# A change to a kernel

A Trainium2 kernel in raw Bass for eight cores. Each change is traced through the code before it is run; then its result is given, and at the end why.

## The inputs

From the reference program:

~~~python
kernel_name = 'mk_macaron_d1_jaxref_r8_aea259'
_drawn_inputs = setup_inputs
def setup_inputs(seed: int=0):
    np.random.seed(seed)
    _w = jnp.asarray
    def _L0_attn_setup():
        import jax, jax.numpy as jnp
        import numpy as np
        NUM_HEADS = 16
        key = jax.random.key(seed)
        ks = jax.random.split(key, 11)
        B, S, D = (4, 128, 128)
        M = 128
        hd = D // NUM_HEADS
        s = 0.02
        return {'x': jax.random.normal(ks[0], (B, S, D), jnp.float32), 'Wq': jax.random.normal(ks[1], (D, D), jnp.float32) * s, 'bq': jax.random.normal(ks[2], (D,), jnp.float32) * s, 'Wk': jax.random.normal(ks[3], (D, D), jnp.float32) * s, 'bk': jax.random.normal(ks[4], (D,), jnp.float32) * s, 'Wv': jax.random.normal(ks[5], (D, D), jnp.float32) * s, 'bv': jax.random.normal(ks[6], (D,), jnp.float32) * s, 'Wo': jax.random.normal(ks[7], (D, D), jnp.float32) * s, 'bo': jax.random.normal(ks[8], (D,), jnp.float32) * s, 'rel_k': jax.random.normal(ks[9], (2 * M + 1, hd), jnp.float32), 'rel_v': jax.random.normal(ks[10], (2 * M + 1, hd), jnp.float32)}
    _L0_attn_in = _L0_attn_setup()
    def _L0_ffn_setup():
        import jax, jax.numpy as jnp
        import numpy as np
        HIDDEN = 128
        INTER = 512
        key = jax.random.key(seed)
        k1, k2, k3, k4, k5 = jax.random.split(key, 5)
        hidden_states = jax.random.normal(k1, (4, 256, HIDDEN), dtype=jnp.float32)
        W1 = jax.random.normal(k2, (HIDDEN, INTER), dtype=jnp.float32) * (1.0 / np.sqrt(HIDDEN))
        b1 = jax.random.normal(k3, (INTER,), dtype=jnp.float32) * 0.02
        W2 = jax.random.normal(k4, (INTER, HIDDEN), dtype=jnp.float32) * (1.0 / np.sqrt(INTER))
        b2 = jax.random.normal(k5, (HIDDEN,), dtype=jnp.float32) * 0.02
        return {'hidden_states': hidden_states, 'W1': W1, 'b1': b1, 'W2': W2, 'b2': b2}
    _L0_ffn_in = _L0_ffn_setup()
    _d = {'L0_attn_x': _L0_attn_in['x'], 'L0_attn_Wq': _L0_attn_in['Wq'], 'L0_attn_bq': _L0_attn_in['bq'], 'L0_attn_Wk': _L0_attn_in['Wk'], 'L0_attn_bk': _L0_attn_in['bk'], 'L0_attn_Wv': _L0_attn_in['Wv'], 'L0_attn_bv': _L0_attn_in['bv'], 'L0_attn_Wo': _L0_attn_in['Wo'], 'L0_attn_bo': _L0_attn_in['bo'], 'L0_attn_rel_k': _L0_attn_in['rel_k'], 'L0_attn_rel_v': _L0_attn_in['rel_v'], 'L0_ffn_W1': _L0_ffn_in['W1'], 'L0_ffn_b1': _L0_ffn_in['b1'], 'L0_ffn_W2': _L0_ffn_in['W2'], 'L0_ffn_b2': _L0_ffn_in['b2']}
    _x0 = _d['L0_attn_x']
    _d['L0_attn_x'] = jax.random.normal(jax.random.fold_in(jax.random.key(seed), 1), (8, 512, 128), dtype=_x0.dtype)
    del _x0
    return _d
def setup_inputs(seed=0):
    import zlib
    import numpy as np
    out = dict(_drawn_inputs(seed))
    spreads = {}
    factors = {'L0_attn_Wq': 6.465,
     'L0_attn_bq': 8.0,
     'L0_attn_Wk': 8.0,
     'L0_attn_bk': 8.0,
     'L0_attn_Wv': 7.096,
     'L0_attn_bv': 8.0,
     'L0_attn_bo': 3.181,
     'L0_attn_rel_k': 5.117,
     'L0_ffn_b1': 5.104,
     'L0_ffn_b2': 3.433}
    for name, (base, spread) in spreads.items():
        noise = np.random.default_rng([zlib.crc32(name.encode()), seed]).standard_normal(out[name].shape)
        drawn = base * np.exp(spread * noise) if base else spread * noise
        out[name] = jnp.asarray(drawn.astype(out[name].dtype))
    for name, factor in factors.items():
        out[name] = (out[name] * factor).astype(out[name].dtype)
    return out
~~~

## The kernel

This version passes the check below. Parts that the changes do not touch are left out, as marked.

~~~python
from contextlib import ExitStack
import numpy as np
import concourse.bass as bass
from concourse import mybir
F32 = mybir.dt.float32
BF16 = mybir.dt.bfloat16
ALU = mybir.AluOpType
ACT = mybir.ActivationFunctionType
AX = mybir.AxisListType.X
CORES = 8
P = 128
S, D = 512, 128
H, HD = 16, 8
INTER = 512
REL = 128
NC = S // P
UQ = 32
UPG = P // UQ
UNITS = S // UQ
COLS = H * UQ
HALF_S = S // 2
EPS = 1e-5
SCALE = float(HD) ** -0.5
PAIRS = [(0, 0), (0, 1), (0, 2), (1, 0), (1, 1), (1, 2), (2, 0), (2, 1)]
PARTS = 3
NP = len(PAIRS)
Q_ROWS = [slice(0, 3), slice(3, 6), slice(6, 8)]
HALF = NP * HD
TR0, TRW = 512, 1024
NEARW = 2 * REL + 1
TV0 = 2 * P - 1
TVW = 3 * P
QUAD = 4
TILES = P // (QUAD * HD)
# ... lines 35 to 41 stand in the diff
def small_constants():
    p = np.arange(P)
    ident = np.eye(P, dtype=np.float32)
    part = np.zeros((P, PARTS), np.float32)
    part[p, [PAIRS[r % NP][1] for r in p]] = 1
    own = np.zeros((P, 2, QUAD), np.float32)
    own[p, p // 32 % 2, QUAD - 1 - (p % 32) // HD] = 1
    spread = np.zeros((P, 2, P), np.float32)
    gather = np.zeros((P, 2, P), np.float32)
    for h in range(H):
        quad, place, region = seat(h)
        for d in range(HD):
            spread[32 * quad + SUM_ROW + place, region, HD * h + d] = 1
            gather[32 * quad + HD * place + d, region, HD * h + d] = 1
    sel = np.zeros((P, 2, 3, 32), np.float32)
    for place in range(3):
        sel[p, p // HALF, place, HD * place + p % HD] = 1
    return np.ascontiguousarray(np.concatenate(
        [ident, part, own.reshape(P, -1), spread.reshape(P, -1), gather.reshape(P, -1), sel.reshape(P, -1)], axis=1))
def stack_constants():
    p, r = np.arange(P)[:, None], np.arange(P)[None, :]
    head, hp, pair = p % 32 // HD, r // HALF, np.array(PAIRS)[r % NP]
    same_d = p % HD == (r % HALF) // NP
    mats = [same_d & (head == 2 * al + hp) & (pair[:, :, 1] == i) for al in range(2) for i in range(PARTS)]
# ... lines 66 to 68 left out
CW = small_constants().shape[1]
# ... lines 70 to 73 left out
def build(nc, x, wqT, wkT, wvT, woT, bq, bk, bv, bo, relk_rows, relv, w1, b1, w2, b2, cst, stk, out):
    with ExitStack() as ctx:
        def sb(name, shape, dt=F32):
            return ctx.enter_context(nc.sbuf_tensor(name, shape, dt))
        def ps(name, shape):
            return ctx.enter_context(nc.psum_tensor(name, shape, F32))
        def sem(name):
            return ctx.enter_context(nc.semaphore(name))
        stack_q = nc.dram_tensor("stack_q", (3, H, HD, NP, S), BF16).ap()
        relv_ext = nc.dram_tensor("relv_ext", (2 * TV0 + 1, HD), F32).ap()
        w1_sb = sb("w1_sb", [P, INTER])
        w2_sb = sb("w2_sb", [P, NC, D])
# ... lines 86 to 94 stand in the diff
        own = cst_sb[:, C_OWN:C_SPREAD].rearrange("p (a b) -> p a b", a=2)
# ... lines 96 to 102 stand in the diff
        tv = sb("tv", [P, TVW * HD])
        x1 = sb("x1", [P, NC, D])
        xn3 = sb("xn3", [P, D])
        st4, mv4, rstd4 = sb("st4", [P, NC, 6]), sb("mv4", [P, NC, 2]), sb("rstd4", [P, NC])
        var4, var, minus_half = sb("var4", [P, NC]), sb("var", [P, 1]), sb("minus_half", [P, NC])
        st, mv, rstd = sb("st", [P, 6]), sb("mv", [P, 2]), sb("rstd", [P, 1])
        xn3T = sb("xn3T", [P, P])
        h3T = [sb(f"h3T{i}", [P, NC, P]) for i in range(2)]
        x2 = [sb(f"x2_{i}", [P, D]) for i in range(NC)]
        out_sb = [sb(f"out_sb{i}", [P, D]) for i in range(NC)]
        k2 = sb("k2", [P, H // 2, S], BF16)
        qh = sb("qh", [P, 2, H, P], BF16)
        qq = sb("qq", [P, 2, H, P], BF16)
        v_pad = sb("v_pad", [P, NC, H, 32])
        v_far = sb("v_far", [P, NC, H, 32])
        w = [sb(f"weights{i}", [P, NC, H, P]) for i in range(W_BUFS)]
        mtmp = sb("mtmp", [P, 2, H, UQ])
        mx = [sb(f"mx{i}", [P, COLS]) for i in range(2)]
        top = [sb(f"top{i}", [P, UPG]) for i in range(2)]
        mb = [sb(f"mb{i}", [P, COLS]) for i in range(2)]
        rown = sb("rown", [P, H, HALF])
        o_sb = sb("o_sb", [P, 2, P])
        rden, attT = sb("rden", [P, P]), sb("attT", [P, P])
        xn4 = [w[0][:, 0, NC * i:NC * i + NC, :] for i in range(2)]
        xnT = [w[0][:, 1, 0:NC, :].rearrange("p m t -> p (m t)"), xn2T[:]]
# ... lines 128 to 135 left out
        stk_f, qp, qe, qo, q_rest = room(2, [SEL_N * P // 2] + 3 * [PARTS * S // 2] + [S])
        stk_bf = stk_f.bitcast(BF16).rearrange("p (n r) -> p n r", n=SEL_N)
        kp, qp, qe, qo = (t.bitcast(BF16).rearrange("p (i s) -> p i s", i=PARTS) for t in (kp, qp, qe, qo))
        ps_s = ps("ps_s", [P, NC * COLS])
        ps_x = ps("ps_x", [P, 4 * 512])
        ps_m = ps_x[:, 0:512]
        ps_r = ps_x[:, 512:1024]
        def ps_o(G):
            return ps_x[:, 1024:1536] if G < NC - 1 else ps_s[:, 3 * COLS:4 * COLS]
        def post(G, i):
            if G == NC - 1:
                bank = (ps_s[:, 2 * COLS:3 * COLS], ps_s[:, 0:COLS], ps_s[:, COLS:2 * COLS], ps_m)[i]
                return bank[:, 0:P]
            return ps_x[:, 1536 + P * i:1536 + P * (i + 1)]
        x_loaded, cst_loaded, up_loaded, down_loaded = sem("x_loaded"), sem("cst_loaded"), sem("up_loaded"), sem("down_loaded")
        qkv_loaded, stk_loaded, relk_loaded = sem("qkv_loaded"), sem("stk_loaded"), sem("relk_loaded")
        ext_made, late_loaded, tv_loaded = sem("ext_made"), sem("late_loaded"), sem("tv_loaded")
        zeros_set, halves_set, zeroed, qeo_zeroed = sem("zeros_set"), sem("halves_set"), sem("zeroed"), sem("qeo_zeroed")
        ones_set, seats_set = sem("ones_set"), sem("seats_set")
        stats, var_made, rstds, xn_made = sem("stats"), sem("var_made"), sem("rstds"), sem("xn_made")
        transposed, xnT_made = sem("transposed"), sem("xnT_made")
        up_done, relu_done, down_done = sem("up_done"), sem("relu_done"), sem("down_done")
        half_made, xb_made, x1_made, x1_biased = sem("half_made"), sem("xb_made"), sem("x1_made"), sem("x1_biased")
        q_done, k_done, later_q_done, v_done = sem("q_done"), sem("k_done"), sem("later_q_done"), sem("v_done")
# ... lines 160 to 166 stand in the diff
        q_stored = sem("q_stored")
        q_ready = [sem(f"q_ready{g}") for g in range(NC)]
        scored, evacuated = sem("scored"), sem("evacuated")
        mtmp_made, maxed, max_known = sem("mtmp_made"), sem("maxed"), sem("max_known")
        max_turned, top_made, max_copied = sem("max_turned"), sem("top_made"), sem("max_copied")
        shifted, exped = sem("shifted"), sem("exped")
        rel_done = sem("rel_done")
        masked, w_read, o_done, o_copied = sem("masked"), sem("w_read"), sem("o_done"), sem("o_copied")
        compacted, rden_made, att_made = sem("compacted"), sem("rden_made"), sem("att_made")
        projected, x2_transposed = sem("projected"), sem("x2_transposed")
        x2_up_done, x2_down_done = sem("x2_up_done"), sem("x2_down_done")
        x2_made, x2_stats, x2_rstd, xn3_made = sem("x2_made"), sem("x2_stats"), sem("x2_rstd"), sem("xn3_made")
        x2_var, x2_biased = sem("x2_var"), sem("x2_biased")
        xn3T_made, h3_made, h3_last, fin_made = sem("xn3T_made"), sem("h3_made"), sem("h3_last"), sem("fin_made")
        out_stored = sem("out_stored")
        x_t = x.rearrange("(t p) d -> p t d", p=P)
        out_t = out.rearrange("(t p) d -> t p d", p=P)
        cst_loads = [(cst_sb[:, 0:C_SPREAD], cst[:, 0:C_SPREAD])]
        up_loads = [(w1_sb[:], w1), (b1_sb[:], b1)]
        relk_loads = [(relk_f, relk_rows)]
# ... lines 187 to 220 stand in the diff
                rows = slice(HALF * hp, HALF * hp + HALF)
                sp.dma_start(qh[rows, g % 2].rearrange("r (a hp) q -> r hp a q", hp=2)[:, hp],
                             stack_q[0].rearrange("(a hp) d c s -> hp (d c) a s", hp=2)[hp][:, :, q]
                             ).then_inc(q_ready[g], 16)
                sp.dma_start(qq[rows, g % 2], stack_q[1 + hp].rearrange("h d c s -> (d c) h s")[:, :, q]
                             ).then_inc(q_ready[g], 16)
        block = ctx.enter_context(nc.Block())
        @block.sync
        def _(sp):
            sp.dma_start(x_in, x_t).then_inc(x_loaded, 16)
            for loads, loaded in ((cst_loads, cst_loaded), (up_loads, up_loaded), (relk_loads, relk_loaded), (down_loads, down_loaded),
# ... lines 232 to 240 stand in the diff
            sp.dma_start(relv_ext[mid + NEARW:, :],
                         bass.AP(relv.tensor, 2 * REL * HD, [[0, mid], [1, HD]])).then_inc(ext_made, 16)
            sp.wait_ge(ext_made, 48)
            sp.dma_start(tv[:], bass.AP(relv_ext.tensor, 0, [[HD, P], [1, TVW * HD]])).then_inc(tv_loaded, 16)
            for n, cols in enumerate(LATER):
                for i, pairs in enumerate(Q_ROWS):
                    sp.wait_ge(even_odd[n], 2 * (i + 1))
                    for k, src in enumerate((qp, qe, qo)):
                        sp.dma_start(stack_q[k].rearrange("h d c s -> (h d) c s")[:, pairs, cols],
                                     src[:, i:i + 1, cols].to_broadcast([P, len(range(NP)[pairs]), cols.stop - cols.start])
                                     ).then_inc(q_stored, 16)
                if n == 0:
                    sp.wait_ge(q_stored, N_STORED)
                    load_queries(sp, 1)
            sp.wait_ge(q_stored, 2 * N_STORED)
            for g in range(2, NC):
                sp.wait_ge(scored, NC * UPG * (g - 1))
                load_queries(sp, g)
            for G in range(NC):
                sp.wait_ge(fin_made, G + 1)
                sp.dma_start(out_t[G], out_sb[G][:]).then_inc(out_stored, 16)
            sp.wait_ge(out_stored, 16 * NC)
        @block.tensor
        def _(pe):
            def transpose_half(i, hf):
                for m in (2 * hf, 2 * hf + 1):
                    pe.wait_ge(xn_made, NC * i + m + 1)
                    bank = ps_s[:, HALF_S * hf:HALF_S * hf + HALF_S] if i else ps_x[:, 512 * hf:512 * hf + HALF_S]
                    mm = pe.transpose(bank[:, P * (m % 2):P * (m % 2) + P], xn4[i][:, m, :], ident)
                mm.then_inc(transposed, 1)
            def warm(n, bank):
                for _ in range(n):
                    pe.matmul(bank, zeros[:, 0:P], zeros[:], start=True, stop=True)
            def stack_queries(i):
                pe.wait_ge(q_part[i], 1)
                for beta in range(4):
                    for b in range(4):
                        mm = pe.matmul(ps_x[:, 512 * b + P * beta:512 * b + P * beta + P],
                                       stk_bf[32 * b:32 * b + 32, SEL_R + PARTS * beta + i, :], qp[32 * b:32 * b + 32, i, 0:P],
                                       start=(i == 0 and beta == 0), stop=(i == PARTS - 1 and beta == 3), skip_group_check=True)
                if i == PARTS - 1:
                    mm.then_inc(q_stacked, 1)
            def stack_keys(hf):
                for i in range(PARTS):
                    pe.wait_ge(k_part[i], hf + 1)
                    for al in range(2):
                        for b in range(4):
                            mm = pe.matmul((ps_s, ps_x)[hf][:, 512 * b + HALF_S * al:512 * b + HALF_S * (al + 1)],
                                           stk_bf[32 * b:32 * b + 32, SEL_K + PARTS * al + i, :],
                                           kp[32 * b:32 * b + 32, i, HALF_S * hf:HALF_S * (hf + 1)],
# ... lines 291 to 309 stand in the diff
                if j == 0 and g > 0 and 0 in chunks:
                    pe.wait_ge(q_ready[g], 64)
                for c in chunks:
                    if c % 2 == 0:
                        at_least(pe, evacuated, 2 * t + c // 2 - 1)
                    bank = ps_s[:, COLS * c:COLS * c + COLS]
                    for a in range(H // 2):
                        pe.matmul(bank[:, 2 * UQ * a:2 * UQ * (a + 1)], k2[:, a, P * c:P * c + P],
                                  qh[:, g % 2, 2 * a:2 * a + 2, UQ * j:UQ * j + UQ],
                                  start=(a == 0), stop=False, skip_group_check=True)
                    if abs(c - g) <= 1:
                        cols = bank.rearrange("p (h q) -> p h q", h=H)
                        for q in range(0, UQ, 2):
                            j0 = P * (c - g) - UQ * j - q + TR0
                            mm = pe.matmul(cols[:, :, q:q + 2], tr[:, j0:j0 + P],
                                           qq[:, g % 2, :, UQ * j + q:UQ * j + q + 2],
                                           start=False, stop=(q == UQ - 2), skip_group_check=True)
                    else:
                        j0 = TRW - P if c > g else 0
                        mm = pe.matmul(bank, tr[:, j0:j0 + P], qq[:, g % 2, :, UQ * j:UQ * j + UQ],
                                       start=False, stop=True, skip_group_check=True)
                    mm.then_inc(scored, 1)
            def turn(u):
                pe.wait_ge(maxed, u + 1)
                at_least(pe, max_copied, u)
                for b in range(UPG):
                    mm = pe.transpose(ps_m[:, P * b:P * b + P], mx[u % 2][:, P * b:P * b + P], ident)
                mm.then_inc(max_turned, 1)
            def spread_max(u):
                pe.wait_ge(top_made, u + 1)
                for b in range(UPG):
                    mm = pe.transpose(ps_m[:, P * b:P * b + P], top[u % 2][:, b:b + 1].to_broadcast([P, P]), ident)
                mm.then_inc(max_known, 1)
            def values(G, chunks):
                first, last = CHUNK_HALVES[G][0][0], CHUNK_HALVES[G][1][-1]
                pe.wait_ge(exped, UPG * (G + 1) + (1 if G == NC - 1 and last in chunks else 0))
                if first in chunks:
# ... lines 347 to 350 left out
                    if G == 0:
                        for laid in v_laid:
                            pe.wait_ge(laid, 4)
                for c in chunks:
                    v = v_far if abs(c - G) > 1 else v_pad
                    for n, h in enumerate(BY_QUADRANT):
                        quad, _, region = seat(h)
                        mm = pe.matmul(ps_o(G)[32 * quad:32 * quad + 32, P * region:P * region + P], v[:, c, h, :],
                                       w[G % W_BUFS][:, c, h, :], start=(c == first and n < 4), stop=False,
                                       skip_group_check=True)
                if last in chunks:
                    mm.then_inc(w_read, 1)
            def relative(u):
                G, j = divmod(u, UPG)
# ... lines 365 to 370 stand in the diff
                    at_least(pe, masked, 2 * G)
                near = [c for c in range(NC) if abs(c - G) <= 1]
                for op in range(UQ // ROWQ * j, UQ // ROWQ * (j + 1)):
                    for c in near:
                        for jj in range(TILES):
                            q0 = ROWQ * op + QUAD * jj
                            i0 = P * (c - G) - q0 + TV0 - (QUAD - 1)
                            mm = pe.matmul(ps_r[32 * jj:32 * jj + 32, H * QUAD * op:H * QUAD * (op + 1)],
                                           tv[:, HD * i0:HD * (i0 + QUAD)], w[G % W_BUFS][:, c, :, q0:q0 + QUAD],
                                           start=(c == near[0]), stop=(c == near[-1]))
                mm.then_inc(rel_done, 1)
            def select(G):
                pe.wait_ge(masked, 2 * (G + 1))
                for n in range(0, H, 4):
                    for pair in range(2):
                        for h in BY_QUADRANT[n:n + 4]:
                            quad, place, region = seat(h)
                            cols = ps_o(G)[32 * quad:32 * quad + 32, P * region:P * region + P]
                            mm = pe.matmul(cols.rearrange("p (o a r) -> p o a r", a=2, r=2 * QUAD)[:, :, pair],
                                           sel[:, pair, place, :], rown[:, h].rearrange("p (o r) -> p o r", r=2 * QUAD),
                                           start=False, stop=(region == 1 and pair == 1), skip_group_check=True)
                mm.then_inc(o_done, 1)
            def compact(G):
# ... lines 394 to 396 left out
                for n, rows in enumerate((spread, gather)):
                    for region in range(2):
                        mm = pe.matmul(post(G, n), rows[:, region, :], o_sb[:, region, :],
                                       start=(region == 0), stop=(region == 1))
                    mm.then_inc(compacted, 1)
            def project(G):
                pe.wait_ge(att_made, G + 1)
                pe.matmul(post(G, 0), attT[:], wo_sb[:], start=True, stop=True).then_inc(projected, 1)
# ... lines 405 to 407 left out
            def up(G):
                pe.wait_ge(xn3T_made, G + 1)
                for i in range(NC):
                    mm = pe.matmul(post(G, i), w1_sb[:, P * i:P * i + P], xn3T[:], start=True, stop=True)
                    if i == NC - 1 or G == NC - 1:
                        mm.then_inc(x2_up_done, 1)
            def down(G):
                if G < NC - 1:
                    pe.wait_ge(h3_made, G + 1)
                for i in range(NC):
                    if G == NC - 1:
                        pe.wait_ge((h3_made, h3_last)[i % 2], (G + 1, 1)[i % 2] + i // 2)
                    mm = pe.matmul(post(G, 0), h3T[G % 2][:, i, :], w2_sb[:, i, :], start=(i == 0), stop=(i == NC - 1))
                mm.then_inc(x2_down_done, 1)
# ... lines 422 to 426 left out
            for hf in range(2):
                pe.wait_ge(xnT_made, hf + 1)
                for i in range(NC):
                    mm = pe.matmul(ps_s[:, HALF_S * (NC * hf + i):HALF_S * (NC * hf + i + 1)], w1_sb[:, P * i:P * i + P],
                                   xnT[0][:, HALF_S * hf:HALF_S * (hf + 1)], start=True, stop=True)
                    if i % 2 == 1:
                        mm.then_inc(up_done, 1)
            pe.wait_ge(down_loaded, 16 * len(down_loads))
            for hf in range(2):
                pe.wait_ge(relu_done, hf + 1)
                for m in (2 * hf, 2 * hf + 1):
                    for i in range(NC):
                        mm = pe.matmul(ps_x[:, 512 * (2 + hf) + P * (m % 2):512 * (2 + hf) + P * (m % 2) + P],
                                       hT[:, i, P * m:P * m + P], w2_sb[:, i, :], start=(i == 0), stop=(i == NC - 1))
                mm.then_inc(down_done, 1)
            pe.wait_ge(qkv_loaded, 16 * len(qkv_loads))
            for hf in range(2):
                warm(WARM_NORM[hf], ps_x[:, S * hf:S * hf + S])
                transpose_half(1, hf)
                pe.wait_ge(xnT_made, 2 + hf + 1)
                if hf == 0:
                    pe.matmul(ps_s[:, S:S + HALF_S], wq_sb[:], xnT[1][:, 0:HALF_S], start=True, stop=True).then_inc(q_done, 1)
                pe.matmul(ps_s[:, S * (2 + hf):S * (2 + hf) + HALF_S], wk_sb[:],
                          xnT[1][:, HALF_S * hf:HALF_S * (hf + 1)], start=True, stop=True).then_inc(k_done, 1)
# ... lines 451 to 453 left out
                stack_queries(i)
            pe.wait_ge(q_left, 1)
            pe.wait_ge(k_left, 2)
            warm(WARM_SPLIT, ps_s[:, 0:S])
# ... lines 458 to 470 stand in the diff
            project_later_queries()
            project_values()
            scores(1, (0, 1))
# ... lines 474 to 584 left out
        def _(act):
            def copy_half(i, hf):
                act.wait_ge(transposed, 2 * i + hf + 1)
                bank = ps_s[:, HALF_S * hf:HALF_S * hf + HALF_S] if i else ps_x[:, 512 * hf:512 * hf + HALF_S]
                act.copy(xnT[i][:, HALF_S * hf:HALF_S * (hf + 1)], bank).then_inc(xnT_made, 1)
            def evacuate(t, pair):
# ... lines 591 to 596 left out
                dst = w[g % W_BUFS][:, 2 * pair:2 * pair + 2, :, UQ * j:UQ * j + UQ].rearrange("p c h q -> p (c h) q")
                src = ps_s[:, 2 * COLS * pair:2 * COLS * (pair + 1)].rearrange("p (a q) -> p a q", q=UQ)
                act.copy(dst, src).then_inc(evacuated, 1)
# ... lines 600 to 605 left out
            def copy_max(u):
                act.wait_ge(max_known, u + 1)
                at_least(act, shifted, u - 1)
                act.copy(mb[u % 2][:], ps_m).then_inc(max_copied, 1)
            def copy_o(G):
                act.wait_ge(o_done, G + 1)
                at_least(act, compacted, 2 * G)
                act.copy(o_sb[:].rearrange("p r q -> p (r q)"), ps_o(G)[:, 0:2 * P]).then_inc(o_copied, 1)
            def copy_x2(G):
                act.wait_ge(x2_transposed, G + 1)
                act.copy(xn3T[:], post(G, 0)).then_inc(xn3T_made, 1)
# ... lines 617 to 628 left out
            for hf in range(2):
                for i in range(NC):
                    act.wait_ge(up_done, 2 * hf + i // 2 + 1)
                    ins = act.activation(hT[:, i, HALF_S * hf:HALF_S * (hf + 1)],
                                         ps_s[:, HALF_S * (NC * hf + i):HALF_S * (NC * hf + i + 1)], ACT.Relu,
                                         bias=b1_sb[:, i:i + 1])
                ins.then_inc(relu_done, 1)
            act.wait_ge(tr_step, 8)
            for n in range(2):
                rows, a, z = slice(HALF * n, HALF * n + HALF), TR0 - REL + n, TR0 + REL + n
                act.copy(tr[rows, 0:a], tr[rows, a:a + 1].to_broadcast([HALF, a])).then_inc(tr_step, 1)
                act.copy(tr[rows, z + 1:TRW], tr[rows, z:z + 1].to_broadcast([HALF, TRW - z - 1])).then_inc(tr_step, 1)
            def upper_queries():
                act.wait_ge(q_done, 1)
                act.activation(qp[:, 0, 0:HALF_S], ps_s[:, S:S + HALF_S], ACT.Identity, bias=bq_sb[:, 0:1]).then_inc(q_part[0], 1)
            def middle_queries():
                act.wait_ge(q_left, 1)
                act.copy(qp[:, 1, 0:HALF_S], q_rest[:, 0:HALF_S]).then_inc(q_part[1], 1)
            def upper_keys(hf):
                act.wait_ge(k_done, hf + 1)
                act.activation(kp[:, 0, HALF_S * hf:HALF_S * (hf + 1)], ps_s[:, S * (2 + hf):S * (2 + hf) + HALF_S],
                               ACT.Identity, bias=bk_sb[:, 0:1]).then_inc(k_part[0], 1)
            def middle_keys(hf):
# ... lines 652 to 669 stand in the diff
            act.wait_ge(qkv_loaded, 16 * len(qkv_loads))
            copy_half(1, 0)
            upper_queries()
            upper_keys(0)
            copy_half(1, 1)
            middle_queries()
# ... lines 676 to 685 stand in the diff
            later_queries()
# ... lines 687 to 694 stand in the diff
            evacuate(3, 0)
            evacuate(3, 1)
            copy_max(1)
            evacuate(4, 0)
# ... lines 699 to 765 left out
        def _(dve):
            def moments(i, src, chunks):
                lo, hi = chunks[0], chunks[-1] + 1
                n0 = 2 * NC * i + 2 * lo
                for m in chunks:
                    dve.bn_stats(st4[:, m, :], src[:, m, :]).then_inc(stats, 1)
# ... lines 772 to 775 left out
                dve.tensor_scalar(var4[:, lo:hi], mv4[:, lo:hi, 1], EPS, None, ALU.add).then_inc(var_made, 1)
            def normalise(i, src, chunks):
                dve.wait_ge(rstds, 1 if i == 0 else 2 + chunks[0] // 2)
                for m in chunks:
                    dve.tensor_scalar(xn4[i][:, m, :], src[:, m, :], mv4[:, m, 0:1], rstd4[:, m:m + 1],
                                      ALU.subtract, ALU.mult).then_inc(xn_made, 1)
            def first_residual(hf):
                dve.wait_ge(down_done, hf + 1)
                dve.wait_ge(xb_made, 1)
                dve.scalar_tensor_tensor(out=x1[:, 2 * hf:2 * hf + 2, :],
                                         in0=ps_x[:, 512 * (2 + hf):512 * (2 + hf) + HALF_S].rearrange("p (m d) -> p m d", m=2),
                                         scalar=0.5, in1=xb[:, 2 * hf:2 * hf + 2, :],
                                         op0=ALU.mult, op1=ALU.add).then_inc(x1_made, 1)
            def left_queries():
                dve.wait_ge(q_part[0], 1)
                dve.scalar_tensor_tensor(out=q_rest[:, 0:HALF_S], in0=ps_s[:, S:S + HALF_S], scalar=bq_sb[:, 0:1],
                                         in1=qp[:, 0, 0:HALF_S], op0=ALU.add, op1=ALU.subtract).then_inc(q_left, 1)
            def left_keys(hf):
                cols = slice(HALF_S * hf, HALF_S * (hf + 1))
                dve.wait_ge(k_part[0], hf + 1)
                dve.scalar_tensor_tensor(out=k_rest[:, cols], in0=ps_s[:, S * (2 + hf):S * (2 + hf) + HALF_S],
                                         scalar=bk_sb[:, 0:1], in1=kp[:, 0, cols],
                                         op0=ALU.add, op1=ALU.subtract).then_inc(k_left, 1)
            def lower_queries():
                dve.wait_ge(q_part[1], 1)
                dve.tensor_tensor(qp[:, 2, 0:P], q_rest[:, 0:P], qp[:, 1, 0:P], ALU.subtract).then_inc(q_part[2], 1)
            def lower_keys(hf):
# ... lines 803 to 815 stand in the diff
                for parity in parities:
                    own_cols = rown[:].rearrange("p h (o j q) -> p h o j q", j=2, q=QUAD)[:, :, :, parity]
                    keep = own[:, parity, :].unsqueeze(1).unsqueeze(1).to_broadcast([P, H, P // ROWQ, QUAD])
                    dve.tensor_tensor(own_cols, ps_r.rearrange("p (o h q) -> p h o q", h=H, q=QUAD), keep,
# ... lines 820 to 857 left out
            def second_residual(G):
                dve.wait_ge(projected, G + 1)
                dve.wait_ge(x1_biased, 1)
                dve.tensor_tensor(x2[G][:], post(G, 0), x1[:, G, :], ALU.add).then_inc(x2_made, 1)
            def second_moments(G):
# ... lines 863 to 867 left out
                dve.tensor_scalar(var[:], mv[:, 1:2], EPS, None, ALU.add).then_inc(x2_var, 1)
# ... lines 869 to 873 left out
            def finish(G):
                dve.wait_ge(x2_down_done, G + 1)
                dve.wait_ge(x2_biased, G + 1)
                dve.scalar_tensor_tensor(out=out_sb[G][:], in0=post(G, 0), scalar=0.5, in1=x2[G][:],
                                         op0=ALU.mult, op1=ALU.add).then_inc(fin_made, 1)
            dve.memset(zeros[:], 0.0).then_inc(zeros_set, 1)
            dve.memset(qh[:, 0].rearrange("p h q -> p (h q)").bitcast(F32), 0.0).then_inc(zeroed, 1)
            dve.memset(qq[:, 0].rearrange("p h q -> p (h q)").bitcast(F32), 0.0).then_inc(zeroed, 1)
# ... lines 882 to 886 left out
            dve.tensor_copy(relk_part, relk_f).then_inc(tr_step, 1)
            dve.wait_ge(tr_step, 1)
            dve.tensor_tensor(relk_rest, relk_f, relk_part, ALU.subtract).then_inc(tr_step, 1)
            dve.tensor_scalar(relk_mix, relk_part, part[:, 0:1], None, ALU.mult).then_inc(tr_step, 1)
            dve.wait_ge(tr_step, 3)
            dve.tensor_copy(relk_part, relk_rest).then_inc(tr_step, 1)
            dve.wait_ge(tr_step, 4)
            dve.tensor_tensor(relk_rest, relk_rest, relk_part, ALU.subtract).then_inc(tr_step, 1)
            dve.scalar_tensor_tensor(out=relk_mix, in0=relk_part, scalar=part[:, 1:2], in1=relk_mix,
                                     op0=ALU.mult, op1=ALU.add).then_inc(tr_step, 1)
            dve.wait_ge(tr_step, 6)
            for n in range(2):
                rows, j0 = slice(HALF * n, HALF * n + HALF), TR0 - REL + n
                dve.scalar_tensor_tensor(out=tr[rows, j0:j0 + NEARW], in0=relk_rest[rows], scalar=part[rows, 2:3],
                                         in1=relk_mix[rows], op0=ALU.mult, op1=ALU.add).then_inc(tr_step, 1)
            first_residual(0)
            dve.wait_ge(x1_made, 1)
            moments(1, x1, range(0, 2))
            first_residual(1)
            normalise(1, x1, range(0, 2))
            dve.wait_ge(x1_made, 2)
            moments(1, x1, range(2, 4))
            normalise(1, x1, range(2, 4))
            dve.wait_ge(qkv_loaded, 16 * len(qkv_loads))
            left_queries()
            left_keys(0)
# ... lines 913 to 922 stand in the diff
                    dve.wait_ge(x2_up_done, NC + i)
                    dve.tensor_scalar(h3T[(NC - 1) % 2][:, i, :], post(NC - 1, i), b1_sb[:, i:i + 1], 0.0, ALU.add,
                                      ALU.max).then_inc(h3_last, 1)
# ... lines 926 to 934 stand in the diff
            top_of(1)
            unit_max(2)
            shift(0, (slice(0, NC),))
            pair_max(3)
            unit_max(3)
            top_of(2)
            shift(1, (slice(0, NC),))
# ... lines 942 to 944 left out
            shift(2, (slice(0, NC),))
# ... lines 946 to 949 left out
            shift(3, (slice(0, NC),))
            top_of(5)
            unit_max(6)
            shift(4, (slice(0, NC),))
            pair_max(7)
            shift(5, (slice(0, NC),))
# ... lines 956 to 1023 left out
        def _(pool):
            def root(norm, lo, hi):
                pool.wait_ge(var_made, norm)
                pool.tensor_tensor(rstd4[:, lo:hi], var4[:, lo:hi], minus_half[:, lo:hi], ALU.pow).then_inc(rstds, 1)
            def later_block(n):
                cols = LATER[n]
                for i in range(PARTS):
                    pool.wait_ge(q_part[i] if i < 2 else q_low, n + 1)
                    for k, dst in enumerate((qe, qo)):
                        pool.tensor_copy(dst[:, i, cols].rearrange("p (s two) -> p s two", two=2)[:, :, k],
                                         qp[:, i, cols].rearrange("p (s two) -> p s two", two=2)[:, :, k]
                                         ).then_inc(even_odd[n], 1)
                    if i == 1:
                        pool.tensor_tensor(qp[:, 2, cols], q_rest[:, cols], qp[:, 1, cols], ALU.subtract).then_inc(q_low, 1)
# ... lines 1038 to 1044 stand in the diff
            pool.memset(qh[:, 1].rearrange("p h q -> p (h q)").bitcast(F32), 0.0).then_inc(zeroed, 1)
            pool.wait_ge(down_loaded, 16 * len(down_loads))
            pool.tensor_scalar(b2_half[:], b2_sb[:], 0.5, None, ALU.mult).then_inc(half_made, 1)
            pool.wait_ge(half_made, 1)
            pool.wait_ge(x_loaded, 16)
            pool.tensor_tensor(xb, x_in, b2_half[:].unsqueeze(1).to_broadcast([P, NC, D]),
                               ALU.add).then_inc(xb_made, 1)
            pool.wait_ge(ones_set, 2)
            for dst in (v_pad, v_far):
                for place in range(4):
                    lo, hi, step = (place, 12, 3) if place < 3 else (12, H, 1)
                    c1 = SUM_ROW + place % 3
                    ins = pool.memset(dst[:, :, lo:hi:step, c1:c1 + 1], 1.0)
            ins.then_inc(seats_set, 1)
            for dst in (qe, qo):
                pool.memset(dst.rearrange("p i s -> p (i s)").bitcast(F32), 0.0).then_inc(qeo_zeroed, 1)
            for hf in range(2):
                root(2 + hf, 2 * hf, 2 * hf + 2)
            pool.wait_ge(qeo_zeroed, 2)
# ... lines 1064 to 1076 stand in the diff
            def bias_x2(G):
                pool.wait_ge(xn3_made, G + 1)
                pool.tensor_tensor(x2[G][:], x2[G][:], b2_half[:], ALU.add).then_inc(x2_biased, 1)
            for G in range(NC):
# ... lines 1081 to 1084 left out
def kernel(**inputs):
    import concourse.bacc as bacc
    from concourse.bass_utils import run_bass_kernel_spmd
    a = {k.removeprefix("L0_"): np.asarray(v) for k, v in inputs.items()}
    def rows(v):
        return np.broadcast_to(v, (P, v.shape[0]))
# ... lines 1091 to 1097 stand in the diff
    }
    shared = {k: np.ascontiguousarray(v) for k, v in shared.items()}
    maps = [{"x": np.ascontiguousarray(a["attn_x"][c]), **shared} for c in range(CORES)]
    nc = bacc.Bacc("TRN2", target_bir_lowering=False, num_devices=CORES)
    args = [nc.dram_tensor(k, v.shape, mybir.dt.from_np(v.dtype), kind="ExternalInput").ap()
            for k, v in maps[0].items()]
    out = nc.dram_tensor("out", (S, D), F32, kind="ExternalOutput").ap()
    build(nc, *args, out)
    r = run_bass_kernel_spmd(nc, maps, core_ids=list(range(CORES)))
    return np.stack([r.results[c]["out"] for c in range(CORES)])
~~~

## The check

Each version is built for the chip and then run in the instruction-level simulator with its race detector on. The run must end, and the outputs must be finite and agree with the reference within bounds. A version can fail by a data race, a semaphore race, a deadlock, NaN or inf, wrong values, a read of memory that it has not written, or a refusal by the build. The simulator fills memory that was never written with NaN and refuses most reads of bytes that still belong to an earlier tile.

## Change 1, to the kernel above

~~~diff
--- before.py
+++ after.py
@@ -35,7 +35,7 @@
 ROWQ = QUAD * TILES
 SUM_ROW = 3 * HD
 W_BUFS = 3
-WARM_NORM, WARM_SPLIT, WARM_END = (7, 3), 3, 4
+WARM_NORM, WARM_SPLIT, WARM_END = (7, 3), 8, 4
 def seat(h):
     return (h // 3, h % 3, 0) if h < 12 else (h - 12, 0, 1)
 BY_QUADRANT = sorted(range(H), key=lambda h: (seat(h)[2], seat(h)[1], seat(h)[0]))
@@ -86,9 +86,9 @@
         wq_sb, wk_sb, wv_sb, wo_sb = (sb(n, [P, D]) for n in ("wq_sb", "wk_sb", "wv_sb", "wo_sb"))
         b1_sb = sb("b1_sb", [P, NC])
         bq_sb, bk_sb = sb("bq_sb", [P, 1]), sb("bk_sb", [P, 1])
-        bv_sb, bo_sb, b2_sb = sb("bv_sb", [P, D]), sb("bo_sb", [P, D]), sb("b2_sb", [P, D])
+        bv_sb, bo_sb, b2_sb = sb("bv_sb", [P, 1]), sb("bo_sb", [P, D]), sb("b2_sb", [P, D])
         b2_half = sb("b2_half", [P, D])
-        relv_far = sb("relv_far", [P, 2, HD])
+        relv_far = sb("relv_far", [P, NC, HD])
         cst_sb = sb("cst_sb", [P, CW])
         ident = cst_sb[:, 0:P]
         part = cst_sb[:, C_PART:C_OWN]
@@ -96,7 +96,7 @@
         spread = cst_sb[:, C_SPREAD:C_SPREAD + 2 * P].rearrange("p (a b) -> p a b", a=2)
         gather = cst_sb[:, C_SPREAD + 2 * P:C_SEL].rearrange("p (a b) -> p a b", a=2)
         sel = cst_sb[:, C_SEL:CW].rearrange("p (a b c) -> p a b c", a=2, b=3)
-        ones_row = sb("ones_row", [1, P])
+        bias_row = sb("bias_row", [P, D])
         xn2T = sb("xn2T", [P, S])
         zeros = sb("zeros", [P, S], BF16)
         tr = sb("tr", [P, TRW], BF16)
@@ -160,7 +160,8 @@
         k_part, q_part = [[sem(f"{n}_part{i}") for i in range(PARTS)] for n in "kq"]
         k_left, q_left, later_q, later_q_left = sem("k_left"), sem("q_left"), sem("later_q"), sem("later_q_left")
         q_low, even_odd = sem("q_low"), [sem("even_odd1"), sem("even_odd2")]
-        tr_step, ones_made = sem("tr_step"), sem("ones_made")
+        tr_step = sem("tr_step")
+        bias_row_made, bias_summed = sem("bias_row_made"), sem("bias_summed")
         q_stacked, k_stacked = sem("q_stacked"), sem("k_stacked")
         q_cast_act, q_cast_dve, k_cast_act, k_cast_dve = sem("q_cast_act"), sem("q_cast_dve"), sem("k_cast_act"), sem("k_cast_dve")
         v_laid = [sem("v_pad_laid"), sem("v_far_laid")]
@@ -187,34 +188,33 @@
         down_loads = [(w2_sb[:], w2.rearrange("(c p) d -> p c d", p=P)), (b2_sb[:], b2)]
         qkv_loads = [(wk_sb[:], wkT), (wq_sb[:], wqT), (bk_sb[:], bk), (bq_sb[:], bq), (wv_sb[:], wvT), (bv_sb[:], bv)]
         late_loads = [(cst_sb[:, C_SPREAD:CW], cst[:, C_SPREAD:CW]), (bo_sb[:], bo), (wo_sb[:], woT)]
-        N_LATE = len(late_loads) + 2
+        N_LATE = len(late_loads) + NC
         def at_least(e, s, n):
             if n > 0:
                 e.wait_ge(s, n)
-        def lay_values(copy, n):
-            src, dst = ps_x[:, 512 * (2 + n):512 * (3 + n)].rearrange("p (c d) -> p c d", c=NC), (v_pad, v_far)[n]
+        def lay_values(n):
+            src, dst = ps_x[:, 512 * (2 + n):512 * (3 + n)].rearrange("p (c h d) -> p c h d", c=NC, d=HD), (v_pad, v_far)[n]
             for place in range(4):
                 lo, hi, step = (place, 12, 3) if place < 3 else (12, H, 1)
                 c0 = HD * (place % 3)
-                copy(dst[:, :, lo:hi:step, c0:c0 + HD],
-                     src.rearrange("p c (h d) -> p c h d", d=HD)[:, :, lo:hi:step, :]).then_inc(v_laid[n], 1)
+                yield dst[:, :, lo:hi:step, c0:c0 + HD], src[:, :, lo:hi:step, :]
         LAST_HALVES = [slice(NC // 2, NC), slice(0, NC // 2)]
         CHUNK_HALVES = [((0, 1), (2, 3))] * (NC - 1) + [((2, 3), (0, 1))]
         LATER = [slice(P, 2 * P), slice(2 * P, S)]
         N_STORED = 16 * 3 * PARTS
-        def cast_queries(copy, share, of_heads, q):
+        def cast_queries(copy, share, of_heads):
             rows = slice(HALF * share, HALF * share + HALF)
-            src = ps_x[rows].rearrange("r (h q) -> r h q", h=H)[:, :, q]
+            src = ps_x[rows].rearrange("r (h q) -> r h q", h=H)
             if of_heads:
-                return copy(qh[rows, 0, :, q].rearrange("r (a hp) q -> r hp a q", hp=2)[:, share],
+                return copy(qh[rows, 0].rearrange("r (a hp) q -> r hp a q", hp=2)[:, share],
                             src.rearrange("r (a hp) q -> r hp a q", hp=2)[:, share])
-            return copy(qq[rows, 0, :, q].rearrange("r h (q two) -> r two h q", two=2)[:, share],
+            return copy(qq[rows, 0].rearrange("r h (q two) -> r two h q", two=2)[:, share],
                         src.rearrange("r h (q two) -> r two h q", two=2)[:, share])
-        QUERY_HALVES = [slice(0, HALF), slice(HALF, P)]
+        K_SHARE = [4, 6]
         def cast_keys(copy, share, hf):
-            bank = (ps_s, ps_x)[hf][:, 1024 * share:1024 * share + 1024]
-            return copy(k2[:, 4 * share:4 * share + 4, HALF_S * hf:HALF_S * (hf + 1)],
-                        bank.rearrange("p (a s) -> p a s", a=4))
+            pairs = (slice(0, K_SHARE[hf]), slice(K_SHARE[hf], H // 2))[share]
+            bank = (ps_s, ps_x)[hf].rearrange("p (a s) -> p a s", s=HALF_S)
+            return copy(k2[:, pairs, HALF_S * hf:HALF_S * (hf + 1)], bank[:, pairs])
         def load_queries(sp, g):
             q = slice(P * g, P * g + P)
             for hp in range(2):
@@ -232,9 +232,9 @@
                                   ([(stk_f, stk)], stk_loaded), (qkv_loads, qkv_loaded), (late_loads, late_loaded)):
                 for dst, src in loads:
                     sp.dma_start(dst, src).then_inc(loaded, 16)
-            for n in range(2):
-                sp.dma_start(relv_far[:, n, :],
-                             bass.AP(relv.tensor, n * 2 * REL * HD, [[0, P], [1, HD]])).then_inc(late_loaded, 16)
+            for c in range(NC):
+                sp.dma_start(relv_far[:, c, :],
+                             bass.AP(relv.tensor, c // 2 * 2 * REL * HD, [[0, P], [1, HD]])).then_inc(late_loaded, 16)
             mid = TV0 - REL
             sp.dma_start(relv_ext[mid:mid + NEARW, :], relv).then_inc(ext_made, 16)
             sp.dma_start(relv_ext[0:mid, :], bass.AP(relv.tensor, 0, [[0, mid], [1, HD]])).then_inc(ext_made, 16)
@@ -291,19 +291,15 @@
                                            start=(i == 0 and al == 0), stop=(i == PARTS - 1 and al == 1), skip_group_check=True)
                 mm.then_inc(k_stacked, 1)
             def project_later_queries():
-                pe.matmul(ps_r[:, 0:HALF_S], wq_sb[:], xnT[1][:, HALF_S:S], start=True, stop=True).then_inc(later_q_done, 1)
+                pe.matmul(ps_r[:, 0:HALF_S], wq_sb[:], xnT[1][:, HALF_S:S], start=True, stop=True)
+                pe.wait_ge(late_loaded, 16 * N_LATE)
+                pe.matmul(ps_r[:, HALF_S:HALF_S + P], bv_sb[:].to_broadcast([P, P]), wo_sb[:],
+                          start=True, stop=True).then_inc(later_q_done, 1)
             def project_values():
-                pe.wait_ge(late_loaded, 16 * N_LATE)
-                pe.wait_ge(ones_made, 1)
                 for n in range(2):
-                    bank = ps_x[:, 512 * (2 + n):512 * (3 + n)]
                     for c in range(NC):
-                        cols = bank[:, P * c:P * c + P]
-                        pe.matmul(cols, xnT[1][:, P * c:P * c + P], wv_sb[:], start=True, stop=False)
-                        mm = pe.matmul(cols, ones_row[:], bv_sb[0:1, :], start=False, stop=(n == 0))
-                        if n == 1:
-                            ends = relv_far[0:1, c // 2, :].unsqueeze(1).to_broadcast([1, H, HD])
-                            mm = pe.matmul(cols.rearrange("p (h d) -> p h d", d=HD), ones_row[:], ends, start=False, stop=True)
+                        mm = pe.matmul(ps_x[:, 512 * (2 + n) + P * c:512 * (2 + n) + P * c + P], xnT[1][:, P * c:P * c + P],
+                                       wv_sb[:], start=True, stop=True)
                     mm.then_inc(v_done, 1)
             def scores(t, chunks):
                 g, j = divmod(t, UPG)
@@ -365,6 +361,7 @@
                 pe.wait_ge(exped, u + 1)
                 if u == 0:
                     pe.wait_ge(later_q, 1)
+                    pe.wait_ge(bias_row_made, 1)
                     pe.wait_ge(tv_loaded, 16)
                     pe.wait_ge(late_loaded, 16 * N_LATE)
                 if j == 0:
@@ -458,13 +455,11 @@
             stack_keys(0)
             pe.wait_ge(q_cast_act, 2)
             pe.wait_ge(q_cast_dve, 2)
+            stack_keys(1)
             pe.wait_ge(tr_step, TR_STEPS)
             pe.wait_ge(k_cast_act, 1)
             pe.wait_ge(k_cast_dve, 1)
             scores(0, (0, 1))
-            pe.wait_ge(q_cast_act, 4)
-            pe.wait_ge(q_cast_dve, 4)
-            stack_keys(1)
             pe.wait_ge(k_cast_act, 2)
             pe.wait_ge(k_cast_dve, 2)
             scores(0, (2, 3))
@@ -652,18 +647,23 @@
                 cols = slice(HALF_S * hf, HALF_S * (hf + 1))
                 act.wait_ge(k_left, hf + 1)
                 act.copy(kp[:, 1, cols], k_rest[:, cols]).then_inc(k_part[1], 1)
-            def query_casts(q):
+            def query_cast(of_heads):
                 act.wait_ge(q_stacked, 1)
-                for of_heads in (True, False):
-                    cast_queries(act.copy, 0, of_heads, q).then_inc(q_cast_act, 1)
+                cast_queries(act.copy, 0, of_heads).then_inc(q_cast_act, 1)
             def key_cast(hf):
                 act.wait_ge(k_stacked, hf + 1)
                 cast_keys(act.copy, 0, hf).then_inc(k_cast_act, 1)
             def later_queries():
                 act.wait_ge(later_q_done, 1)
                 act.activation(q_rest[:, HALF_S:S], ps_r[:, 0:HALF_S], ACT.Identity, bias=bq_sb[:, 0:1]).then_inc(later_q, 1)
+                act.copy(bias_row[:], ps_r[:, HALF_S:HALF_S + P]).then_inc(bias_row_made, 1)
                 act.wait_ge(later_q, 1)
                 act.copy(qp[:, 0, HALF_S:S], q_rest[:, HALF_S:S]).then_inc(q_part[0], 1)
+            def near_values():
+                act.wait_ge(seats_set, 1)
+                act.wait_ge(v_done, 1)
+                for dst, src in lay_values(0):
+                    act.copy(dst, src).then_inc(v_laid[0], 1)
             def later_middle():
                 act.wait_ge(later_q_left, 1)
                 act.copy(qp[:, 1, HALF_S:S], q_rest[:, HALF_S:S]).then_inc(q_part[1], 1)
@@ -676,10 +676,10 @@
             middle_keys(0)
             upper_keys(1)
             act.wait_ge(zeroed, ZEROED)
-            query_casts(QUERY_HALVES[0])
+            query_cast(True)
+            middle_keys(1)
+            query_cast(False)
             key_cast(0)
-            middle_keys(1)
-            query_casts(QUERY_HALVES[1])
             key_cast(1)
             evacuate(0, 0)
             evacuate(0, 1)
@@ -687,8 +687,7 @@
             evacuate(1, 0)
             evacuate(1, 1)
             later_middle()
-            act.wait_ge(v_done, 2)
-            lay_values(act.copy, 1)
+            near_values()
             evacuate(2, 0)
             evacuate(2, 1)
             copy_max(0)
@@ -803,13 +802,19 @@
                 cols = slice(HALF_S * hf, HALF_S * (hf + 1))
                 dve.wait_ge(k_part[1], hf + 1)
                 dve.tensor_tensor(kp[:, 2, cols], k_rest[:, cols], kp[:, 1, cols], ALU.subtract).then_inc(k_part[2], 1)
-            def query_casts(q):
+            def query_cast(of_heads):
                 dve.wait_ge(q_stacked, 1)
-                for of_heads in (True, False):
-                    cast_queries(dve.tensor_copy, 1, of_heads, q).then_inc(q_cast_dve, 1)
+                cast_queries(dve.tensor_copy, 1, of_heads).then_inc(q_cast_dve, 1)
             def key_cast(hf):
                 dve.wait_ge(k_stacked, hf + 1)
                 cast_keys(dve.tensor_copy, 1, hf).then_inc(k_cast_dve, 1)
+            def far_values():
+                dve.wait_ge(seats_set, 1)
+                dve.wait_ge(late_loaded, 16 * N_LATE)
+                dve.wait_ge(v_done, 2)
+                for dst, src in lay_values(1):
+                    ends = relv_far[:].unsqueeze(2).to_broadcast(list(src.shape))
+                    dve.tensor_tensor(dst, src, ends, ALU.add).then_inc(v_laid[1], 1)
             def mask(G, parities):
                 dve.wait_ge(rel_done, UPG * (G + 1))
                 at_least(dve, o_done, G)
@@ -913,10 +918,10 @@
             lower_queries()
             lower_keys(0)
             left_keys(1)
-            query_casts(QUERY_HALVES[0])
+            query_cast(True)
+            lower_keys(1)
+            query_cast(False)
             key_cast(0)
-            lower_keys(1)
-            query_casts(QUERY_HALVES[1])
             key_cast(1)
             def relu_rest():
                 for i in (1, 3):
@@ -926,9 +931,7 @@
             pair_max(0)
             unit_max(0)
             pair_max(1)
-            dve.wait_ge(seats_set, 1)
-            dve.wait_ge(v_done, 1)
-            lay_values(dve.tensor_copy, 0)
+            far_values()
             top_of(0)
             unit_max(1)
             pair_max(2)
@@ -1038,7 +1041,6 @@
             pool.memset(minus_half[:], -0.5).then_inc(halves_set, 1)
             pool.memset(v_pad[:], 0.0).then_inc(ones_set, 1)
             pool.memset(v_far[:], 0.0).then_inc(ones_set, 1)
-            pool.memset(ones_row[:], 1.0).then_inc(ones_made, 1)
             pool.wait_ge(halves_set, 1)
             root(1, 0, NC)
             pool.wait_ge(xn_made, NC)
@@ -1064,13 +1066,16 @@
             later_block(0)
             pool.wait_ge(late_loaded, 16 * N_LATE)
             pool.wait_ge(xn_made, 2 * NC)
-            pool.tensor_tensor(x1[:], x1[:], bo_sb[:].unsqueeze(1).to_broadcast([P, NC, D]),
-                               ALU.add).then_inc(x1_biased, 1)
             pool.wait_ge(later_q, 1)
             pool.wait_ge(q_part[0], 2)
             pool.tensor_tensor(q_rest[:, HALF_S:S], q_rest[:, HALF_S:S], qp[:, 0, HALF_S:S],
                                ALU.subtract).then_inc(later_q_left, 1)
             later_block(1)
+            pool.wait_ge(bias_row_made, 1)
+            pool.tensor_tensor(bo_sb[:], bo_sb[:], bias_row[:], ALU.add).then_inc(bias_summed, 1)
+            pool.wait_ge(bias_summed, 1)
+            pool.tensor_tensor(x1[:], x1[:], bo_sb[:].unsqueeze(1).to_broadcast([P, NC, D]),
+                               ALU.add).then_inc(x1_biased, 1)
             def root_x2(G):
                 pool.wait_ge(x2_var, G + 1)
                 pool.tensor_tensor(rstd[:], var[:], minus_half[:, 0:1], ALU.pow).then_inc(x2_rstd, 1)
@@ -1091,7 +1096,7 @@
     shared = {
         "wqT": a["attn_Wq"].T, "wkT": a["attn_Wk"].T, "wvT": a["attn_Wv"].T, "woT": a["attn_Wo"].T,
         "bq": a["attn_bq"].reshape(P, 1), "bk": a["attn_bk"].reshape(P, 1),
-        "bv": rows(a["attn_bv"]), "bo": rows(a["attn_bo"]),
+        "bv": a["attn_bv"].reshape(P, 1), "bo": rows(a["attn_bo"]),
         "relk_rows": np.concatenate([np.repeat(a["attn_rel_k"].T, NP, axis=0)] * 2, axis=0), "relv": a["attn_rel_v"],
         "w1": a["ffn_W1"], "b1": a["ffn_b1"].reshape(NC, P).T, "w2": a["ffn_W2"], "b2": rows(a["ffn_b2"]),
         "cst": small_constants(), "stk": stack_constants(),
~~~

### Trace

1. The diff, in order.
- `WARM_SPLIT` 3 to 8, on `ps_s[:, 0:S]`.
- `bv_sb` becomes [P,1], `relv_far` [P,4,8]; `ones_row` becomes `bias_row` [P,D].
- Semaphores: `ones_made` out, `bias_row_made` and `bias_summed` in.
- `N_LATE` becomes 3+4; `lay_values` becomes a generator; `cast_queries` covers all q; `K_SHARE` splits keys 4/4, then 6/2.
- SP: four `relv_far` loads.
- PE: `bv @ woT` into `ps_r[:, 256:384]`; plain value projections; `bias_row_made` wait in `relative`; `stack_keys(1)` before `scores(0,(0,1))`.
- ACT: two query casts, `bias_row` copy, near values. DVE: two query casts, far values with an add.
- Pool: `ones_row` memset out; bias sum and x1 add after `later_block(1)`.
- Host: `bv` reshaped to (P,1).

2. Warm-up. Eight matmuls write `ps_s` bank 0 after `q_left` 1 and `k_left` 2. The waits are unchanged, and `stack_keys(0)` starts a new group there with `start=(i == 0 and al == 0)`. Only the count differs.

3. Space: `bias_row` takes 512 B per partition, as did the reserved `ones_row`; `bv_sb` shrinks by about 508 B and `relv_far` grows by 64 B. No growth. Semaphores rise by one, from roughly a hundred against the 256 on the core, of which some are reserved.

4. Late loads. Three list entries plus `for c in range(NC)` give 7 DMAs, total 112, and every wait is for 16*7=112. Only the full total is waited on, so partial counts cannot satisfy it. Chunk c takes relv row 256*(c//2): rows 0,0,256,256. Chunks 0 and 1 are far only for G above them, chunks 2 and 3 only for G below, the same ends as the old `relv_far[0:1, c // 2, :]`.

5. Query casts. `q_stacked` comes after all four `ps_x` banks are written. ACT reads rows 0:64 and DVE rows 64:128, which are different quadrants, so the collision rule in the Trainium skill's PSUM page (bank × quadrant) is not met. For heads, out and in are [64,8,128]; for pairs, [64,16,64]. Each engine now increments twice, and PE waits for 2 and 2, which now means the whole query block. The removed waits for 4 are gone from the printed text. Whether an elided line waits for more is not visible.

6. Does `stack_keys(1)` overwrite unread queries? It writes all of `ps_x`, after `pe.wait_ge(q_cast_act, 2)` and `pe.wait_ge(q_cast_dve, 2)`. Both casts on each engine are complete then. The move is safe.

7. Is there a cycle? `stack_keys(1)` needs `k_part[1]` at 2, from ACT `middle_keys(1)`, which stands after `query_cast(True)` and needs `k_left` 2. DVE issues `left_keys(1)` before its query casts. `k_part[2]` at 2 comes from DVE `lower_keys(1)`, between its casts, waiting on ACT's `k_part[1]`. ACT's first cast needs `q_stacked` and `zeroed`; PE's `stack_queries` needs `lower_queries`, earlier on DVE. `key_cast(0)` needs `k_stacked` 1, from `stack_keys(0)`, which needs no cast. All edges point backwards in time.

8. Key casts. `rearrange("p (a s) -> p a s", s=HALF_S)` gives a=8 over 2048 columns. The stack writes at 512*b+256*al, so a=2b+al, as before. For hf=0, ACT takes a 0..3 (banks 0,1) and DVE 4..7 (banks 2,3). For hf=1, ACT takes 0..5 (banks 0,1,2) and DVE 6,7 (bank 3). No shared bank, and the eight pairs are each written once.

9. `key_cast(1)` may now run beside `scores(0,(0,1))`. Scores read `k2[:, a, P*c:P*c+P]` for c=0,1, columns 0..255; the cast writes columns 256..511. The bytes are disjoint. Scores write `ps_s` banks 0,1 while the cast reads `ps_x`. `ps_s` itself was released by `k_cast_act` and `k_cast_dve` at 1, and each engine increments that semaphore in its own order. Chunks 2,3 wait for 2.

10. Later queries and the bias. PE writes `ps_r` (bank 1) after both casts reached 2, so no key remains unread. The second matmul has `start=True` in the same bank: does it spoil the first? By the PSUM page only bits are cleared, not data, and nothing accumulates onto the first result afterwards. The single `later_q_done` sits on the second matmul, and matmuls complete in program order, so ACT reads neither early nor beside a PE write to that bank.

11. Operand legality: `bv_sb[:].to_broadcast([P, P])` is a step-0 fp32 stationary operand in SBUF. `bv_sb` was covered by the `qkv_loaded` wait on PE, `wo_sb` by the new `late_loaded` wait before it. The result is out[m,n] = sum_k bv[k]·woT[k,n], the same on all rows.

12. Arithmetic. Attention weights are divided by their own sum, so a constant bv added to every value becomes bv after normalisation, and projection makes it bv·woT. `project` uses `attT` and `wo_sb` in the same d order. Adding it to bo replaces the old bias row in both `v_pad` and `v_far`. The algebra holds.

13. Who reuses `ps_r`? `relative(0)` waits for `later_q` and now `bias_row_made`, so the ACT copy is done before `start` writes there. ACT reaches `later_queries` without depending on `relative`.

14. Values. PE writes banks 2 and 3 of `ps_x`; the removed waits were `late_loaded` (now earlier on the same queue) and `ones_made` (no reader left). `wv_sb` is in `qkv_loads`. ACT reads bank 2 after `v_done` 1 while PE may write bank 3; DVE reads bank 3 after 2. Each helper yields four pieces: heads 0,3,6,9; 1,4,7,10; 2,5,8,11; 12..15, so each `v_laid` reaches 4, which `values(0)` awaits before bank 2 is used for output. Both helpers wait for `seats_set`, after the pool's memsets.

15. Far add: in0 is PSUM [P,4,4,8], in1 is SBUF [P,4,1,8] broadcast to that. That is one PSUM input and three free dimensions, all from partition 0. DVE waits for `late_loaded` itself. `far_values` follows `pair_max(1)`; its producers on PE precede `scores(1, ...)`, so nothing circles.

16. Pool. `later_block(1)` needs ACT `later_middle`, which needs `later_q_left`, issued before that block. Then `bias_row_made` guards the SBUF read, `bias_summed` separates writing `bo_sb` from reading it, and `xn_made` 2*NC still precedes the x1 update. `second_residual` waits for `x1_biased`, so the later add delays but does not race. Pool touches no PSUM.

17. Weighing: no fault followed from the printed lines. The riskiest access is the shared use of `ps_r` by later queries and bias, closed by `pe.wait_ge(bias_row_made, 1)` in `relative`; next is `stack_keys(1)` over `ps_x`, closed by the two cast waits for 2. The forecast is that this version should pass, with residual doubt from the elided lines.

Verdict before the run: it passes the check (chance of passing: 88 in 100).

### Result

The version passed the check.

## Why change 1 passed

A near version failed with a data race:

~~~text
PsumBankConflict: PSUM bank conflict (core 0): Activation READ(ps_x) and the earlier PE WRITE(ps_x) both use PSUM bank 5, partitions 0-31, and nothing orders them: the earlier instruction is PE instruction #217 and engine Activation is only synchronized with PE instructions through #216.
Prior Instruction I-385 :  PE Matmult wait:S[late_loaded]>=112 out=[dt.float32@ps_x_set+768:[[2048, 128], [1, 128]]] in=[dt.float32@wo_sb_set:[[128, 128], [1, 128]], dt.float32@bv_sb_set:[[1, 128], [0, 128]]] start_tensor_calc=True stop_tensor_calc=True tile_size=(128, 128) tile_position=(0, 0)  update:S[bias_row_done]++1
[cut]
~~~

From that version to this one:

~~~diff
--- before.py
+++ after.py
@@ -162,5 +162,5 @@
         q_low, even_odd = sem("q_low"), [sem("even_odd1"), sem("even_odd2")]
         tr_step = sem("tr_step")
-        bias_row_done, bias_row_made, bias_summed = sem("bias_row_done"), sem("bias_row_made"), sem("bias_summed")
+        bias_row_made, bias_summed = sem("bias_row_made"), sem("bias_summed")
         q_stacked, k_stacked = sem("q_stacked"), sem("k_stacked")
         q_cast_act, q_cast_dve, k_cast_act, k_cast_dve = sem("q_cast_act"), sem("q_cast_dve"), sem("k_cast_act"), sem("k_cast_dve")
@@ -292,8 +292,8 @@
                 mm.then_inc(k_stacked, 1)
             def project_later_queries():
-                pe.matmul(ps_r[:, 0:HALF_S], wq_sb[:], xnT[1][:, HALF_S:S], start=True, stop=True).then_inc(later_q_done, 1)
+                pe.matmul(ps_r[:, 0:HALF_S], wq_sb[:], xnT[1][:, HALF_S:S], start=True, stop=True)
                 pe.wait_ge(late_loaded, 16 * N_LATE)
                 pe.matmul(ps_r[:, HALF_S:HALF_S + P], bv_sb[:].to_broadcast([P, P]), wo_sb[:],
-                          start=True, stop=True).then_inc(bias_row_done, 1)
+                          start=True, stop=True).then_inc(later_q_done, 1)
             def project_values():
                 for n in range(2):
@@ -657,5 +657,4 @@
                 act.wait_ge(later_q_done, 1)
                 act.activation(q_rest[:, HALF_S:S], ps_r[:, 0:HALF_S], ACT.Identity, bias=bq_sb[:, 0:1]).then_inc(later_q, 1)
-                act.wait_ge(bias_row_done, 1)
                 act.copy(bias_row[:], ps_r[:, HALF_S:HALF_S + P]).then_inc(bias_row_made, 1)
                 act.wait_ge(later_q, 1)
~~~

The place most likely to break was PSUM bank 5, `ps_r`. The change puts a second product, `bv_sb` against `wo_sb`, in columns 256 to 383 of the bank whose columns 0 to 255 hold the later queries, which ACT reads. The Trainium skill's PSUM page gives the rule: two engines may not use one bank × quadrant at once, disjoint columns included.

In this version `.then_inc(later_q_done, 1)` sits on the second matmul. ACT's `act.wait_ge(later_q_done, 1)` stands before both of its reads. Matmuls complete in program order, so both products are in place and PE has finished with them. The later overwrite by `relative` is held by `pe.wait_ge(bias_row_made, 1)`.

The near version incremented `later_q_done` on the first matmul and `bias_row_done` on the second. Its `ACT.Identity` read of `ps_r[:, 0:HALF_S]` waited only for the first. The message names the unordered write: the Matmult at `ps_x_set+768` (512 + 256), PE instruction #217, with Activation synchronized only through #216, likely the first matmul. The reading instruction is cut off; it is likely that `ACT.Identity` read. The `bias_row_done` wait came after it. Bytes were disjoint, but the bank was shared.

On a chip. No chip run of this version is shown, and a pass in the simulator leaves that open.

The trace in hindsight. The forecast was right. Step 10 decided it: one `later_q_done` on the second matmul, so ACT does not read "beside a PE write to that bank". Step 17 then pairs that risk with the wrong line: "the shared use of `ps_r` by later queries and bias, closed by `pe.wait_ge(bias_row_made, 1)`". That wait only holds back the overwrite in `relative`; the sharing is closed by the placement of `.then_inc(later_q_done, 1)`. The other counts hold on recounting: 7 late DMAs and 112, keys 4/4 then 6/2, four pieces per `v_laid`. Step 5 left open whether an unprinted line waits for more than 2 query casts; the pass settles that none hangs. Step 13 took ACT's path to `later_queries` partly through left-out lines.

To carry over. When a second matmul is added to a PSUM bank × quadrant that another engine already reads, check that the reader's first wait covers that matmul, or that the matmul itself waits for the reads, even where the columns are disjoint.
